# A change to a kernel

A Trainium2 kernel in raw Bass. Each change is traced through the code before it is run; then its result is given, and at the end why.

## The inputs

From the reference program:

~~~python
kernel_name = 'mk_seq_postln_d1_jaxref_r4_5f6fe2'
~~~

The reference program's inputs, by name, type and shape:

~~~text
L0_attn_x: float32 [2, 2048, 256]
L0_attn_Wq: float32 [256, 1024]
L0_attn_Wk: float32 [256, 1024]
L0_attn_Wv: float32 [256, 1024]
L0_attn_Wproj: float32 [1024, 256]
L0_attn_q_rms_w: float32 [64]
L0_attn_k_rms_w: float32 [64]
L0_attn_omega: float32 [16]
L0_attn_u: float32 [16, 64]
L0_ffn_w1_w: float32 [1024, 256]
L0_ffn_w1_s: float32 [1024]
L0_ffn_w2_w: float32 [1024, 256]
L0_ffn_w2_s: float32 [1024]
L0_ffn_h1_w: float32 [1024, 1024]
L0_ffn_h1_s: float32 [1024]
L0_ffn_h2_w: float32 [1024, 1024]
L0_ffn_h2_s: float32 [1024]
L0_ffn_w3_w: float32 [256, 1024]
L0_ffn_w3_s: float32 [256]
~~~

## The kernel

This version passes the check below. Parts that the changes do not touch are left out, as marked.

~~~python
import concourse.bass as bass
from concourse import mybir
from contextlib import ExitStack
F32 = mybir.dt.float32
F32R = mybir.dt.float32r
I32 = mybir.dt.int32
ACT = mybir.ActivationFunctionType
ALU = mybir.AluOpType
AX = mybir.AxisListType
B, T, C = 2, 2048, 256
H, D = 16, 64
HID = 1024
P = 128
TT = T // P
KC = C // P
QB = 512
NQB = T // QB
TQ = QB // P
NEG = -1.0e30
EPS_RMS, EPS_U, EPS_LN = 1e-5, 1e-6, 1e-5
NBIAS = 4
KCOLS = D + NBIAS
CK = 2 * D
CV = CK + 2 * KCOLS
WCOLS = CV + 2 * D
R_BIAS, R_SHIFT = D, 96
VCOLS = D + 2
HEADS = B * H
PAIRS = HEADS // 2
UNITS = [(qb, kt) for qb in range(NQB) for kt in range(TQ * (qb + 1))]
MAXES = [(qt, kc) for qt in range(TT) for kc in range(qt // TQ + 1)]
NU, NM = len(UNITS), len(MAXES)
LAG, LAG_LO = 2, 4
IDENT_MADE = 2
GP_CONSTANTS = 8 + H + 5
E_RING, HI_RING, LO_RING, Q_RING = 3, 4, 3, 3
HT = TT // 2
NXT = TT // 2
NTURN = 2 * NQB
SOFTPLUS_PARTS = 7
ROOT_PARTS = 4
GATE_PARTS = SOFTPLUS_PARTS + 2
def units_to(qb):
    return sum(1 for q, _ in UNITS if q <= qb)
def maxes_to(qb):
    return sum(1 for qt, _ in MAXES if qt // TQ <= qb)
def mode_of(v):
    qb, kt = UNITS[v]
    if kt - TQ * qb >= TQ // 2:
        return "F"
    return "F" if kt < TQ * qb and kt % TQ == TQ - 1 else "P"
MODES = [mode_of(v) for v in range(NU)]
def count_of(modes, u):
    n, v = divmod(u, NU)
    return n * sum(m in modes for m in MODES) + sum(m in modes for m in MODES[:v])
def attention_steps():
    extra = []
    def at(when, *step):
        extra.append((when, len(extra), step))
    for j in range(NXT):
        at(-9.0 + 0.01 * j, "x in", 0, j)
        at(-9.0 + 0.01 * j, "x", 0, j)
        at(H - 3.4 + 0.16 * j, "x in", 1, j)
        at(H - 3.1 + 0.16 * j, "x", 1, j)
    for p in range(PAIRS):
        t0 = 2.0 * p
        at(t0 - 2.60, "load", p)
        at(t0 - 2.05, "weights", p)
        for t in range(TT):
            at(t0 - 1.68 + 0.038 * t, "project", p, t)
        for i in range(4):
            at(t0 - 1.36 + 0.06 * i, "square", p, i)
            at(t0 - 1.28 + 0.06 * i, "sum", p, i)
            at(t0 - 1.07 + 0.04 * i, "square", p, i + 4)
            at(t0 - 1.00 + 0.04 * i, "sum", p, i + 4)
        for i in range(ROOT_PARTS):
            at(t0 - 0.84 + 0.01 * i, "root", p, i)
        at(t0 - 0.78, "gate a", p)
        at(t0 - 0.75, "gate exp", p)
        for i in range(8):
            at(t0 - 0.77 + 0.025 * i, "norm", p, i)
        for i in range(GATE_PARTS):
            at(t0 - 0.72 + 0.02 * i, "gate b", p, i)
        for s in range(2):
            n = 2 * p + s
            first = t0 - 0.46 if s == 0 else t0 + 0.015
            at(first, "bias", n)
            for i in range(5):
                at((t0 - 0.89 if s == 0 else t0 + 0.10) + 0.04 * i, "values in", n, i)
            turns = [first + 0.005 + 0.033 * i for i in range(NTURN)]
            for i, when in enumerate(turns):
                at(when, "turn", n, i)
            start, end = (turns[1] + 0.03, t0 + 0.28) if s == 0 else (t0 + 0.29, t0 + 1.29)
            for v, (qt, kc) in enumerate(MAXES):
                qb = qt // TQ
                when = max(start + (end - start) * v / (NM - 1), turns[2 * qb + 1] + 0.03)
                at(when, "max", n, v)
                if v + 1 == maxes_to(qb):
                    at(when + 0.001, "most", n, qb)
                    at(when + 0.03, "shift", n, qb)
    extra.sort()
    steps, done, twice, turned = [], 0, 0, set()
    def extras(until):
        while extra and extra[0][0] <= until:
            step = extra.pop(0)[2]
            steps.append(step)
            if step[0] == "turn":
                turned.add(step)
    extras(0.0)
    length = [min(TQ, TQ * (qb + 1) - kt) for qb, kt in UNITS]
    for u in range(HEADS * NU + LAG_LO):
        if u < HEADS * NU:
            n, v = divmod(u, NU)
            qb, kt = UNITS[v]
            g = n * NQB + qb
            if kt == 0:
                while twice < min(g + Q_RING, HEADS * NQB) and ("turn", twice // NQB, 2 * (twice % NQB) + 1) in turned:
                    steps.append(("twice", *divmod(twice, NQB)))
                    twice += 1
                assert twice > g
            steps.append(("scores", n, v))
            done += length[v]
        if LAG <= u < HEADS * NU + LAG:
            steps.append(("values", *divmod(u - LAG, NU)))
        if u >= LAG_LO:
            n, v = divmod(u - LAG_LO, NU)
            if MODES[v] != "F":
                steps.append(("values rest", n, v))
        last = u - LAG
        if last >= 0 and last < HEADS * NU:
            n, v = divmod(last, NU)
            qb, kt = UNITS[v]
            if kt == TQ * (qb + 1) - 1:
                steps.append(("take", n, qb))
                if qb == 0 and n:
                    steps.append(("sums", n - 1))
                if qb == 1 and n:
                    steps.append(("sums out", n - 1))
        extras(done / sum(length))
    steps += [("sums", HEADS - 1), ("sums out", HEADS - 1)]
    assert not extra
    return steps
def attention(nc, x, wq, wk, wv, q_rms_w, k_rms_w, omega, u, yt_dram, recip_dram):
    ctx = ExitStack()
    with ctx:
        def sb(name, shape, dt=F32):
            return ctx.enter_context(nc.sbuf_tensor(name, shape, dt))
        def pb(name):
            return ctx.enter_context(nc.psum_tensor(name, [P, 512], F32))
        def sem(name):
            return ctx.enter_context(nc.semaphore(name))
        ident = sb("ident", [P, P])
        ident_r = sb("ident_r", [P, P], F32R)
        mask_kq = sb("mask_kq", [P, P], F32R)
        mask_row = sb("mask_row", [P, QB], mybir.dt.bfloat16)
        xt_hi = sb("xt_hi", [P, KC, T], F32R)
        xt_lo = sb("xt_lo", [P, KC, T], F32R)
        w_in = sb("w_in", [P, KC, WCOLS])
        w_hi = sb("w_hi", [P, KC, WCOLS], F32R)
        w_lo = sb("w_lo", [P, KC, WCOLS], F32R)
        wg = sb("wg", [P, KC, H])
        raw = sb("raw", [P, TT, WCOLS])
        sq = sb("sq", [P, 4, HT, D])
        v_main = [sb(f"v_main{i}", [P, TT, VCOLS], F32R) for i in range(2)]
        v_rest = [sb(f"v_rest{i}", [P, TT, VCOLS], F32R) for i in range(2)]
        v_full = [sb(f"v_full{i}", [P, NQB, TQ // 2, VCOLS]) for i in range(2)]
        x_rows = [sb(f"x_rows{i}", [P, 2, C]) for i in range(2)]
        k_split = [sb(f"k_split{i}", [P, T], F32R) for i in range(2)]
        k_ext = [sb(f"k_ext{i}", [P, T], F32R) for i in range(2)]
        q_ext = [sb(f"q_ext{i}", [P, T], F32R) for i in range(2)]
        q_max = [sb(f"q_max{i}", [P, T], F32R) for i in range(2)]
        q_twice = [sb(f"q_twice{i}", [P, QB], F32R) for i in range(Q_RING)]
        bias = [sb(f"bias{i}", [P, TT, NQB]) for i in range(2)]
        away = sb("away", [P, TT, NQB])
        key_no = sb("key_no", [P, TT])
        e_all = sb("e_all", [P, E_RING, QB])
        e_hi = sb("e_hi", [P, HI_RING, QB], F32R)
        e_lo = sb("e_lo", [P, LO_RING, QB], F32R)
        y_out = sb("y_out", [D + 1, 2, QB])
        sums = sb("sums", [P, 2, TT])
        sumsq = sb("sumsq", [P, 4, TT])
        mean_sq = sb("mean_sq", [P, 4, TT])
        rs = sb("rs", [P, 4, TT])
        root_t = sb("root_t", [P, 4, TT])
        g = sb("g", [P, 8, 2, TT])
        c_hi = sb("c_hi", [P, 2, TT], F32R)
        jc_hi = sb("jc_hi", [P, 2, TT], F32R)
        maxes = sb("maxes", [P, TT, NQB])
        neg_max = sb("neg_max", [P, TT + P // 2])
        shift_rows = sb("shift_rows", [TQ, 2, P], F32R)
        omega_eff = sb("omega_eff", [P, H])
        slopes = sb("slopes", [P, H])
        u_norm = sb("u_norm", [P, 2, H])
        half = sb("half", [P, H])
        one = sb("one", [P, KC])
        rms_in = sb("rms_in", [P, 1, D])
        rms_col = sb("rms_col", [D, 2])
        qk_w = sb("qk_w", [D, 1])
        mask_f = sq[:, 0, 0:2, :].rearrange("p a d -> p (a d)")
        pos = sq[:, 2:4, :, :].rearrange("p i a d -> p (i a d)")
        u_gate = e_all[:, 0:2, :].rearrange("p a (h d) -> p (a h) d", d=D)
        u_sq = raw[:].rearrange("p t c -> p (t c)")[:, 0:H * D].rearrange("p (h d) -> p h d", d=D)
        wk_all = raw[:].rearrange("p t c -> p (t c)")[:, H * D:3 * H * D].rearrange("p (k h d) -> p k h d", k=KC, d=D)
        wk_u = raw[:].rearrange("p t c -> p (t c)")[:, 3 * H * D:5 * H * D].rearrange("p (k h d) -> p k h d", k=KC, d=D)
        ps_s = [pb(f"ps_s{i}") for i in range(2)]
        ps_m = [pb(f"ps_m{i}") for i in range(2)]
        ps_v = [pb(f"ps_v{i}") for i in range(2)]
        ps_p = pb("ps_p")
        ps_t = pb("ps_t")
        s_par = sem("s_par")
        s_wk = sem("s_wk")
        s_cg = sem("s_cg")
        s_cv = sem("s_cv")
        s_ce = sem("s_ce")
        s_pw = sem("s_pw")
        s_const = sem("s_const")
        xr_in = [sem(f"xr_in{i}") for i in range(2)]
        xt_full = sem("xt_full")
        xt_first = sem("xt_first")
        xt_done = sem("xt_done")
        w_load = sem("w_load")
        wg_done = sem("wg_done")
        w_first = sem("w_first")
        w_done = sem("w_done")
        pj_full = sem("pj_full")
        pj_free = sem("pj_free")
        sq_done = sem("sq_done")
        ss_done = sem("ss_done")
        root = sem("root")
        gate = sem("gate")
        gate_e = sem("gate_e")
        v_hi = sem("v_hi")
        v_done = sem("v_done")
        bias_done = sem("bias_done")
        tr_full = sem("tr_full")
        tr_free = sem("tr_free")
        qk_hi = sem("qk_hi")
        k_dup = [[sem(f"k_dup{i}{qb}") for qb in range(NQB)] for i in range(2)]
        q_dup = [sem(f"q_dup{i}") for i in range(Q_RING)]
        mx_full = sem("mx_full")
        mx_free = sem("mx_free")
        nm_done = sem("nm_done")
        row_in = [sem(f"row_in{i}") for i in range(2)]
        st_full = sem("st_full")
        hi_done = sem("hi_done")
        ex_done = sem("ex_done")
        lo_by = {"P": sem("lo_by_gp"), "D": sem("lo_by_dve")}
        pv_hi = sem("pv_hi")
        pv_lo = sem("pv_lo")
        y_done = sem("y_done")
        sums_in = [sem(f"sums_in{i}") for i in range(2)]
        sums_done = sem("sums_done")
        sums_out = [sem(f"sums_out{i}") for i in range(2)]
        y_out_done = [sem(f"y_out_done{i}") for i in range(2)]
        steps = attention_steps()
        turn_no = {step: i for i, step in enumerate(s for s in steps if s[0] in ("turn", "shift"))}
        GATE = 2 + 8 + 14 + 4
        ROOT = 3 + 3 * (ROOT_PARTS - 1)
        def units_before(n, qb):
            return NU * n + units_to(qb)
        def k_cols(s):
            return CK + s * KCOLS
        def bias_cols(i):
            return raw[:, :, CK:CV].rearrange("p t (s c) -> p s t c", s=2)[:, :, :, D + i]
        def first_bank(j):
            return (ps_p, ps_v[0])[j % 2]
        split_units = [u_ for u_ in range(HEADS * NU) if MODES[u_ % NU] != "F"]
        def rest_taken(eng, u_):
            m = MODES[u_ % NU]
            eng.wait_ge(lo_by[m], count_of(m, u_) + 1)
        def take_rest(eng, on, n, v):
            u_ = NU * n + v
            qb, kt = UNITS[v]
            off = max(0, kt - TQ * qb) * P
            i = count_of("PD", u_)
            eng.wait_ge(hi_done, i + 1)
            eng.wait_ge(ex_done, u_ + 1)
            if i >= LO_RING:
                eng.wait_ge(pv_lo, i + 1 - LO_RING)
            on.tensor_tensor(e_lo[:, i % LO_RING, off:QB], e_all[:, u_ % E_RING, off:QB],
                             e_hi[:, i % HI_RING, off:QB].bitcast(F32), ALU.subtract).then_inc(lo_by[MODES[v]], 1)
        block = ctx.enter_context(nc.Block())
        @block.sync
        def _(sp):
            sp.dma_start(rms_in[:, 0, :], k_rms_w.partition_broadcast(P)).then_inc(s_par, 16)
            sp.dma_start(omega_eff[:], omega.partition_broadcast(P)).then_inc(s_par, 16)
            sp.dma_start(u_gate.rearrange("p h d -> p (h d)"), u.rearrange("h d -> (h d)").partition_broadcast(P)).then_inc(s_par, 16)
            sp.dma_start(rms_col[:, 0:1], q_rms_w.rearrange("(d o) -> d o", o=1), allow_slow_non_contiguous=True).then_inc(s_par, 16)
            sp.dma_start(rms_col[:, 1:2], k_rms_w.rearrange("(d o) -> d o", o=1), allow_slow_non_contiguous=True).then_inc(s_par, 16)
            for step in steps:
                if step[0] == "x in":
                    b, j = step[1:]
                    i = NXT * b + j
# ... lines 294 to 350 left out
        def _(gp):
            made = [0]
            def link(ins):
                made[0] += 1
                ins.then_inc(s_cg, 1)
                gp.wait_ge(s_cg, made[0])
# ... lines 357 to 381 left out
            for step in steps:
# ... lines 383 to 400 left out
                if step[0] == "values in":
# ... lines 402 to 411 left out
                    elif i < 4:
                        gp.wait_ge(v_hi, 2 * n + i - 1)
                        nc.gpsimd.tensor_tensor(v_rest[s][:, rows, 0:D], v[:, rows, :], v_main[s][:, rows, 0:D].bitcast(F32), ALU.subtract).then_inc(v_done, 1)
                    else:
                        nc.gpsimd.tensor_tensor(v_full[s][:, :, :, 0:D], v.rearrange("p (g t) d -> p g t d", t=TQ)[:, :, TQ // 2:, :],
                                                one[:, 0:1].unsqueeze(2).unsqueeze(3).broadcast_to([P, NQB, TQ // 2, D]), ALU.mult).then_inc(v_done, 1)
# ... lines 418 to 422 left out
        def _(act):
            nc.scalar.preload_act_table(ACT.Exp)
            def softplus_start():
                act.wait_ge(s_cv, 4)
                nc.scalar.activation(g[:, 1, 0, :], g[:, 0, 0, :], ACT.Exp).then_inc(s_ce, 1)
            for step in steps:
                if step[0] == "x":
                    b, j = step[1:]
                    i = NXT * b + j
                    bank = first_bank(j) if b == 0 else ps_p
                    act.wait_ge(xt_full, i + 1)
                    nc.scalar.activation(xt_hi[:, :, j * 2 * P:(j + 1) * 2 * P],
# ... lines 435 to 437 left out
                if step[0] == "project":
# ... lines 439 to 442 left out
                    if t == 0 and p >= 1:
                        act.wait_ge(gate, GATE * p)
                        act.wait_ge(v_done, 3 * 2 * p)
                        act.wait_ge(bias_done, 2 * p)
                    nc.scalar.activation(raw[:, t, :], ps_p[:, 0:WCOLS], ACT.Copy).then_inc(pj_free, 1)
                if step[0] == "gate exp":
                    p = step[1]
                    act.wait_ge(gate, GATE * p + 2)
                    nc.scalar.activation(g[:, 1, :, :], g[:, 0, :, :], ACT.Exp).then_inc(gate_e, 1)
                if step[0] == "turn":
# ... lines 453 to 456 left out
                    if i % 2 == 0:
                        nc.scalar.activation(k_ext[s][0:KCOLS, cols], ps_t[0:KCOLS, :], ACT.Copy).then_inc(qk_hi, 1)
                    else:
                        nc.scalar.activation(q_max[s][0:D, cols], ps_t[0:D, :], ACT.Copy, scale=qk_w[:, 0:1]).then_inc(qk_hi, 1)
                if step[0] == "scores":
# ... lines 462 to 476 left out
                    if u_ >= E_RING:
                        before = u_ - E_RING
                        if MODES[before % NU] == "F":
                            act.wait_ge(pv_hi, before + 1)
                        else:
                            rest_taken(act, before)
                    nc.scalar.activation(e_all[:, u_ % E_RING, off:QB], ps_s[u_ % 2][:, off:QB], ACT.Exp, bias=by).then_inc(ex_done, 1)
        @block.vector
        def _(dve):
# ... lines 486 to 503 left out
            def link(ins):
                count[0] += 1
                ins.then_inc(s_cv, 1)
                dve.wait_ge(s_cv, count[0])
# ... lines 508 to 548 left out
            for step in steps:
                if step[0] == "x":
                    b, j = step[1:]
                    i = NXT * b + j
                    bank = first_bank(j) if b == 0 else ps_p
                    cols = slice(j * 2 * P, (j + 1) * 2 * P)
                    dve.wait_ge(xt_first, i + 1)
# ... lines 556 to 566 left out
                def glink(ins):
                    gated[0] += 1
                    ins.then_inc(gate, 1)
                    dve.wait_ge(gate, gated[0])
                if step[0] == "sum":
                    p, i = step[1:]
                    dve.wait_ge(sq_done, 8 * p + i + 1)
                    nc.vector.tensor_reduce(sumsq[:, i % 4, i // 4 * HT:(i // 4 + 1) * HT], sq[:, i % 4, :, :], AX.X, ALU.add).then_inc(ss_done, 1)
                if step[0] == "root":
# ... lines 576 to 579 left out
                    def rlink(ins):
                        rooted[0] += 1
                        ins.then_inc(root, 1)
                        dve.wait_ge(root, rooted[0])
                    if i == 0:
                        rlink(nc.vector.tensor_scalar(mean_sq[:], sumsq[:], 1.0 / D, EPS_RMS, ALU.mult, ALU.add))
                        rlink(nc.vector.tensor_scalar(root_t[:].bitcast(I32), mean_sq[:].bitcast(I32), 1, None, ALU.logical_shift_right))
                        rlink(nc.vector.tensor_scalar(rs[:].bitcast(I32), root_t[:].bitcast(I32), -1.0, float(0x5F3759DF), ALU.mult, ALU.add))
                    else:
                        rlink(nc.vector.tensor_tensor(root_t[:], rs[:], rs[:], ALU.mult))
                        rlink(nc.vector.scalar_tensor_tensor(root_t[:], root_t[:], -0.5, mean_sq[:], ALU.mult, ALU.mult))
                        rlink(nc.vector.scalar_tensor_tensor(rs[:], root_t[:], 1.5, rs[:], ALU.add, ALU.mult))
                    if i == ROOT_PARTS - 1:
                        assert rooted[0] == ROOT * (p + 1)
                if step[0] == "gate a":
                    p = step[1]
                    gated = [GATE * p]
                    glink(nc.vector.tensor_tensor(g[:, 6, :, :], bias_cols(0), rs[:, 2:4, :], ALU.mult))
                    glink(nc.vector.scalar_tensor_tensor(g[:, 0, :, :], g[:, 6, :, :], -1.0, g[:, 6, :, :], ALU.mult, ALU.min))
                if step[0] == "norm":
                    p, i = step[1:]
                    col, rows = (0, D, k_cols(0), k_cols(1))[i // 2], slice(i % 2 * HT, (i % 2 + 1) * HT)
                    glink(nc.vector.tensor_tensor(raw[:, rows, col:col + D], raw[:, rows, col:col + D],
                                                  rs[:, i // 2, rows].unsqueeze(2).broadcast_to([P, HT, D]), ALU.mult))
                if step[0] == "gate b":
                    p, i = step[1:]
                    first = p % (H // 2) * 2
# ... lines 607 to 620 left out
                if step[0] == "bias":
                    n = step[1]
                    dve.wait_ge(gate, GATE * (n // 2 + 1))
                    if n >= 2:
                        dve.wait_ge(ex_done, NU * (n - 1))
                    nc.vector.tensor_tensor(bias[n % 2][:], away[:], bias_cols(0)[:, n % 2, :].unsqueeze(2).broadcast_to([P, TT, NQB]),
                                            ALU.mult).then_inc(bias_done, 1)
                if step[0] == "turn":
# ... lines 629 to 632 left out
                    if i % 2 == 0:
                        nc.vector.tensor_tensor(k_split[s][D:P, cols], ps_t[0:D, :], k_ext[s][0:D, cols].bitcast(F32),
                                                ALU.subtract).then_inc(tr_free, 1)
                    else:
                        nc.vector.scalar_tensor_tensor(q_ext[s][0:D, cols], ps_t[0:D, :], qk_w[:, 0:1], q_max[s][0:D, cols].bitcast(F32),
                                                       ALU.mult, ALU.subtract).then_inc(tr_free, 1)
                if step[0] == "max":
# ... lines 640 to 646 left out
                    if kc == qt // TQ:
                        nc.vector.tensor_tensor_reduce(ps_m[m % 2][:, 0:width], ps_m[m % 2][:, 0:width], mask_row[:, QB - width:QB],
                                                       1.0, NEG, ALU.add, ALU.max, maxes[:, qt, kc:kc + 1]).then_inc(mx_free, 1)
                    else:
                        nc.vector.tensor_reduce(maxes[:, qt, kc:kc + 1], ps_m[m % 2][:, 0:width], AX.X, ALU.max).then_inc(mx_free, 1)
                if step[0] == "most":
# ... lines 653 to 682 left out
        def _(pe):
            pe.wait_ge(s_cg, IDENT_MADE)
            for step in steps:
                if step[0] == "x":
                    b, j = step[1:]
                    i = NXT * b + j
                    bank = first_bank(j) if b == 0 else ps_p
                    pe.wait_ge(xr_in[j % 2], 16 * (i // 2 + 1))
                    if b == 1 and j == 0:
                        pe.wait_ge(pj_free, TT * (PAIRS // B))
                    if i >= 2:
                        pe.wait_ge(xt_done, i - 1 if b == 0 else i)
                    for k in range(KC):
                        for t in range(2):
# ... lines 697 to 714 left out
                if step[0] == "turn":
                    n, i = step[1:]
                    s = n % 2
                    if i == 0:
                        pe.wait_ge(gate, GATE * (n // 2 + 1))
                    if turn_no[step]:
                        pe.wait_ge(tr_free, turn_no[step])
# ... lines 722 to 763 left out
                if step[0] == "values":
# ... lines 765 to 774 left out
                    if MODES[v] == "F":
                        pe.wait_ge(ex_done, u_ + 1)
                        nc.tensor.matmul(bank[0:VCOLS, off:QB], v_full[s][:, kt // TQ, kt % TQ - TQ // 2, :], e_all[:, u_ % E_RING, off:QB],
                                         start=False, stop=kt == TQ * (qb + 1) - 1, skip_group_check=True).then_inc(pv_hi, 1)
                    else:
                        i = count_of("PD", u_)
                        pe.wait_ge(hi_done, i + 1)
# ... lines 782 to 794 left out
NTOK = 512
NBLK = B * T // NTOK
OC = HID // P
NT = NTOK // P
STAGES = 4
AR = 4
YR = 3
TURN = 6
def split_sum(nc, out, pairs):
    terms = [(a, c) for (ah, al), (ch, cl) in pairs for a, c in ((ah, ch), (ah, cl), (al, ch))]
    for i, (a, c) in enumerate(terms):
        last = nc.tensor.matmul(out, a, c, start=i == 0, stop=i == len(terms) - 1)
    return last
def stage_target(item, half, table):
    hi, lo, row, narrow = table[item]
    if narrow:
        cut = slice((row + 2 * half) * P, (row + 2 * half + 2) * P)
        return [w[:, :, cut].rearrange("p k (o c) -> p o k c", o=2) for w in (hi, lo)]
    return [w[:, 4 * half:4 * half + 4, row * P:(row + 1) * P] for w in (hi, lo)]
def ffn_up(nc, yt_dram, recip_dram, x, wproj, x1_dram, w1_w, w1_s, w2_w, w2_s, h1_w, h1_s, a_dram):
    ctx = ExitStack()
    with ctx:
        def sb(name, shape, dt=F32):
            return ctx.enter_context(nc.sbuf_tensor(name, shape, dt))
        def pb(name):
            return ctx.enter_context(nc.psum_tensor(name, [P, 512], F32))
        def sem(name):
            return ctx.enter_context(nc.semaphore(name))
# ... lines 823 to 883 left out
        NW = 2 * len(table)
        FIRST = 8
        assert NW == FIRST + 2 * OC
        def over_blocks(eng, first_x, body):
            first_x(0)
            body(0, True, True)
            for i in range(1, NBLK - 1):
                body(i, True, False)
            body(NBLK - 1, False, False)
        block = ctx.enter_context(nc.Block())
        def load_x(sp, i):
            rows = x[i * NTOK:(i + 1) * NTOK, :].rearrange("(t p) c -> p t c", p=P)
            if i > 0:
                sp.wait_ge(x1_out, 16 * i)
            sp.dma_start(x_tok[:], rows).then_inc(x_load, 16)
        def load_y(sp, i, c):
            m = OC * i + c
            if m >= YR:
                sp.wait_ge(ylo_done, m + 1 - YR)
            if m >= 2:
                sp.wait_ge(y_scaled, m - 1)
            tok = slice(i * NTOK % T, i * NTOK % T + NTOK)
            for j in range(2):
                head = i * NTOK // T * H + 2 * c + j
                sp.dma_start(y_in[j * D:(j + 1) * D, m % YR, :], yt_dram[head, 0:D, tok]).then_inc(y_load[m % YR], 16)
                sp.dma_start(r_in[j * D:(j + 1) * D, m % 2, :], recip_dram[head, tok].partition_broadcast(D)).then_inc(y_load[m % YR], 16)
        def store_x1(sp, i):
            rows = x1_dram[bass.ds(i * NTOK, NTOK), :].rearrange("(t p) c -> p t c", p=P)
            sp.wait_ge(xt_full, 2 * (i + 1))
            sp.dma_start(rows, x_tok[:]).then_inc(x1_out, 16)
# ... lines 914 to 956 left out
            def root(i):
                gp.wait_ge(var_done, i + 1)
                nc.gpsimd.tensor_tensor(rs[:, 1, :], rs[:, 0, :], power[:], ALU.pow).then_inc(rs_done, 1)
            def first_x(i):
                for m in range(OC * i, OC * (i + 1)):
                    gp.wait_ge(y_load[m % YR], 64 * (m // YR + 1))
                    nc.gpsimd.tensor_tensor(y_in[:, m % YR, :], y_in[:, m % YR, :], r_in[:, m % 2, :], ALU.mult).then_inc(y_scaled, 1)
                root(i)
            def body(i, more, first):
                if more:
                    first_x(i + 1)
            over_blocks(gp, first_x, body)
        @block.scalar
        def _(act):
# ... lines 971 to 973 left out
            def weights(r):
                act.wait_ge(wt_full, r + 1)
                out = stage_target(r // 2, r % 2, table)[0]
                src = ps_t[r % 2][:].rearrange("p (o k c) -> p o k c", o=2, k=2) if table[r // 2][3] \
                    else ps_t[r % 2][:].rearrange("p (k c) -> p k c", k=4)
                nc.scalar.activation(out, src, ACT.Copy).then_inc(wt_hi, 1)
            act.wait_ge(wp_load, 32)
# ... lines 981 to 984 left out
            def split_y(i, c):
                m = OC * i + c
                act.wait_ge(y_scaled, m + 1)
                if m >= 2:
                    act.wait_ge(y_used, m - 1)
                nc.scalar.activation(y_hi[:, m % 2, :], y_in[:, m % YR, :], ACT.Copy).then_inc(yhi_done, 1)
            def turn_x(i):
                for e in range(2):
                    act.wait_ge(xt_full, 2 * i + e + 1)
                    nc.scalar.activation(x_hi[:, :, 2 * e * P:2 * (e + 1) * P],
                                         ps_t[e][:].rearrange("p (k t) -> p k t", k=KC), ACT.Copy).then_inc(xt_hi, 1)
# ... lines 996 to 1020 left out
            def first_x(i):
                for c in range(OC):
                    split_y(i, c)
                turn_x(i)
            over_blocks(act, first_x, body)
        @block.vector
        def _(dve):
# ... lines 1028 to 1030 left out
            def weights(r):
                dve.wait_ge(wt_hi, r + 1)
                hi, lo = stage_target(r // 2, r % 2, table)
                src = ps_t[r % 2][:].rearrange("p (o k c) -> p o k c", o=2, k=2) if table[r // 2][3] \
                    else ps_t[r % 2][:].rearrange("p (k c) -> p k c", k=4)
                nc.vector.tensor_tensor(lo, src, hi.bitcast(F32), ALU.subtract).then_inc(wt_free, 1)
            def split_y(i, c):
                m = OC * i + c
                dve.wait_ge(yhi_done, m + 1)
                nc.vector.tensor_tensor(y_lo[:, m % 2, :], y_in[:, m % YR, :], y_hi[:, m % 2, :].bitcast(F32), ALU.subtract).then_inc(ylo_done, 1)
# ... lines 1041 to 1070 left out
            def turn_x(i):
                for e in range(2):
                    dve.wait_ge(xt_hi, 2 * i + e + 1)
                    cut = slice(2 * e * P, 2 * (e + 1) * P)
                    nc.vector.tensor_tensor(x_lo[:, :, cut], ps_t[e][:].rearrange("p (k t) -> p k t", k=KC),
                                            x_hi[:, :, cut].bitcast(F32), ALU.subtract).then_inc(xt_free, 1)
# ... lines 1077 to 1089 left out
            def first_x(i):
                for c in range(OC):
                    split_y(i, c)
                normalise_x(i)
                turn_x(i)
# ... lines 1095 to 1098 left out
            def weights(r):
                pe.wait_ge(staged[(r // 2) % STAGES], 16 * (r // 2 // STAGES + 1))
                if r >= 2:
                    pe.wait_ge(wt_free, r - 1)
                for q in range(4):
                    last = nc.tensor.transpose(ps_t[r % 2][:, q * P:(q + 1) * P],
                                               stage[(r // 2) % STAGES][:, (4 * (r % 2) + q) * P:(4 * (r % 2) + q + 1) * P], ident[:])
                last.then_inc(wt_full, 1)
# ... lines 1107 to 1122 left out
            def turn_x(i):
                pe.wait_ge(ln_done, i + 1)
                for e in range(2):
                    pe.wait_ge(xt_free, 2 * i + e + 1)
                    for k in range(KC):
                        for t in range(2):
                            last = nc.tensor.transpose(ps_t[e][:, (2 * k + t) * P:(2 * k + t + 1) * P],
                                                       x_tok[:, 2 * e + t, k * P:(k + 1) * P], ident[:])
                    last.then_inc(xt_full, 1)
# ... lines 1132 to 1160 left out
            def first_x(i):
                for c in range(OC):
                    project_y(i, c)
                turn_x(i)
            over_blocks(pe, first_x, body)
def ffn_down(nc, a_dram, x1_dram, h2_w, h2_s, w3_w, w3_s, out):
    ctx = ExitStack()
    with ctx:
        def sb(name, shape, dt=F32):
            return ctx.enter_context(nc.sbuf_tensor(name, shape, dt))
        def pb(name):
            return ctx.enter_context(nc.psum_tensor(name, [P, 512], F32))
        def sem(name):
            return ctx.enter_context(nc.semaphore(name))
# ... lines 1175 to 1217 left out
        NW = 2 * len(table)
        def over_blocks(eng, split_a, body):
            split_a(0)
            body(0, True, True)
            for i in range(1, NBLK - 1):
                body(i, True, False)
            body(NBLK - 1, False, False)
        def weights_at(o):
            return range(2 * (o + 1), NW if o == OC - 1 else 2 * (o + 2))
        block = ctx.enter_context(nc.Block())
        def load_a(sp, i):
            sp.dma_start(a_in[:], a_dram[:, bass.ds(i * NTOK, NTOK)].rearrange("(k p) n -> p k n", p=P)).then_inc(a_load, 16)
        def sp_body(i, more, first):
            sp = nc.sync
            sp.wait_ge(sum_done, 1 + NT * i)
            sp.dma_start(x_tok[:], x1_dram[bass.ds(i * NTOK, NTOK), :].rearrange("(t p) c -> p t c", p=P)).then_inc(x_load, 16)
            if more:
                sp.wait_ge(alo_done, 1 + OC * (i + 1))
                load_a(sp, i + 1)
            sp.wait_ge(ln_done, i + 1)
            sp.dma_start(out[bass.ds(i * NTOK, NTOK), :].rearrange("(t p) c -> p t c", p=P), y[:]).then_inc(out_done, 16)
        @block.sync
        def _(sp):
            sp.dma_start(scale[:], h2_s.rearrange("(o p) -> p o", p=P), allow_slow_non_contiguous=True).then_inc(par, 16)
            sp.dma_start(scale_out[:], w3_s.partition_broadcast(P)).then_inc(par, 16)
            for i, (w, cut) in enumerate(rows):
                if i >= 2:
                    sp.wait_ge(wt_full, 2 * (i - 1))
                sp.dma_start(stage[i % 2][:], w[cut, :]).then_inc(staged[i % 2], 16)
                if i == 1:
                    load_a(sp, 0)
            over_blocks(sp, lambda i: None, sp_body)
            sp.wait_ge(out_done, 1 + 16 * NBLK)
        @block.gpsimd
        def _(gp):
            nc.gpsimd.memset(power[:], -0.5)
            nc.gpsimd.memset(ident[:], 0.0).then_inc(made, 1)
            gp.wait_ge(made, 1)
            nc.gpsimd.affine_select(out=ident[:], in_=ident[:], compare_op=ALU.not_equal, fill=1.0, base=0,
                                    pattern=[[-1, P]], channel_multiplier=1).then_inc(made, 1)
            def body(i, more, first):
                gp.wait_ge(var_done, i + 1)
                nc.gpsimd.tensor_tensor(rs[:, 1, :], rs[:, 0, :], power[:], ALU.pow).then_inc(rs_done, 1)
            over_blocks(gp, lambda i: None, body)
        @block.scalar
        def _(act):
            act.sem_inc(gelu_done, 2)
            nc.scalar.preload_act_table(ACT.Gelu)
            def weights(r):
                act.wait_ge(wt_full, r + 1)
                nc.scalar.activation(stage_target(r // 2, r % 2, table)[0], ps_t[r % 2][:].rearrange("p (k c) -> p k c", k=4),
                                     ACT.Copy).then_inc(wt_hi, 1)
# ... lines 1270 to 1272 left out
            def split_a(i):
                act.wait_ge(a_load, 16 * (i + 1))
                for k in range(OC):
                    if k == 0:
                        act.wait_ge(l3_full, 1 + OC * i)
                    nc.scalar.activation(a_hi[:, k, :], a_in[:, k, :], ACT.Copy).then_inc(ahi_done, 1)
            def body(i, more, first):
                for o in range(OC):
                    for r in weights_at(o) if first else ():
                        weights(r)
                    act.wait_ge(l3_full, 1 + OC * i + o + 1)
# ... lines 1284 to 1293 left out
        def _(dve):
# ... lines 1295 to 1299 left out
            def weights(r):
                dve.wait_ge(wt_hi, r + 1)
                hi, lo = stage_target(r // 2, r % 2, table)
                nc.vector.tensor_tensor(lo, ps_t[r % 2][:].rearrange("p (k c) -> p k c", k=4), hi.bitcast(F32),
                                        ALU.subtract).then_inc(wt_free, 1)
# ... lines 1305 to 1307 left out
            def split_a(i, tiles=range(OC)):
                for k in tiles:
                    dve.wait_ge(ahi_done, OC * i + k + 1)
                    nc.vector.tensor_tensor(a_lo[:, k, :], a_in[:, k, :], a_hi[:, k, :].bitcast(F32), ALU.subtract).then_inc(alo_done, 1)
            def body(i, more, first):
                for o in range(OC):
                    for r in weights_at(o) if first else ():
                        weights(r)
                    dve.wait_ge(bhi_done, OC * i + o + 1)
# ... lines 1317 to 1350 left out
            def weights(r):
                pe.wait_ge(staged[(r // 2) % 2], 16 * (r // 4 + 1))
                if r >= 2:
                    pe.wait_ge(wt_free, r - 1)
                for q in range(4):
                    last = nc.tensor.transpose(ps_t[r % 2][:, q * P:(q + 1) * P],
                                               stage[(r // 2) % 2][:, (4 * (r % 2) + q) * P:(4 * (r % 2) + q + 1) * P], ident[:])
                last.then_inc(wt_full, 1)
# ... lines 1359 to 1388 left out
def program(nc, a, out):
    yt = nc.dram_tensor("yt", (B * H, D + 1, T), F32, kind="Internal").ap()
    recip = nc.dram_tensor("recip_sums", (B * H, T), F32, kind="Internal").ap()
    x1 = nc.dram_tensor("x1", (B * T, C), F32, kind="Internal").ap()
    hidden = nc.dram_tensor("hidden", (HID, B * T), F32, kind="Internal").ap()
    attention(nc, a["L0_attn_x"], a["L0_attn_Wq"], a["L0_attn_Wk"], a["L0_attn_Wv"], a["L0_attn_q_rms_w"], a["L0_attn_k_rms_w"],
              a["L0_attn_omega"], a["L0_attn_u"], yt, recip)
    ffn_up(nc, yt, recip, a["L0_attn_x"], a["L0_attn_Wproj"], x1, a["L0_ffn_w1_w"], a["L0_ffn_w1_s"], a["L0_ffn_w2_w"], a["L0_ffn_w2_s"],
           a["L0_ffn_h1_w"], a["L0_ffn_h1_s"], hidden)
    ffn_down(nc, hidden, x1, a["L0_ffn_h2_w"], a["L0_ffn_h2_s"], a["L0_ffn_w3_w"], a["L0_ffn_w3_s"], out)
SHAPES = {"L0_attn_x": (B * T, C), "L0_attn_Wq": (C, H * D), "L0_attn_Wk": (C, H * D), "L0_attn_Wv": (C, H * D),
# ... lines 1400 to 1403 left out
def kernel(**inputs):
# ... lines 1405 to 1410 left out
    for name, shape in SHAPES.items():
        a = _np.ascontiguousarray(inputs[name]).reshape(shape)
        arrays[f"in_{name}_dram"] = a
        aps[name] = nc.dram_tensor(f"in_{name}_dram", a.shape, _mybir.dt.from_np(a.dtype), kind="ExternalInput").ap()
    out = nc.dram_tensor("out_0_dram", (B * T, C), _mybir.dt.float32, kind="ExternalOutput").ap()
# ... lines 1416 to 1419 left out
~~~

## The check

Each version is built for the chip and then run in the instruction-level simulator with its race detector on. The run must end, and the outputs must be finite and agree with the reference within bounds. A version can fail by a data race, a semaphore race, a deadlock, NaN or inf, wrong values, a read of memory that it has not written, or a refusal by the build. The simulator fills memory that was never written with NaN and refuses most reads of bytes that still belong to an earlier tile. The race detector takes semaphore waits and drains, with what follows from them, as order. Queue order serves between TensorE's matmuls and transposes, except in the row-tile case below; on another engine it does not order a compute instruction's write after an earlier compute instruction's read, whatever the distance. It also counts as data races, when nothing orders them, two engines on one PSUM bank and 32-partition quadrant, reads included; two matmuls from different row tiles of one tiling mode into one bank and quadrant; and two Pool instructions in which different Q7 cores both read or both write the same 16 partitions, the cores being counted from each operand's start partition. A wait on an engine's compute instruction covers its earlier compute instructions. Most reads of SBUF or PSUM bytes last written under another tensor's name are refused, padding included.

## Change 1, to the kernel above

~~~diff
--- before.py
+++ after.py
@@ -75,12 +75,12 @@
             at(t0 - 1.00 + 0.04 * i, "sum", p, i + 4)
         for i in range(ROOT_PARTS):
             at(t0 - 0.84 + 0.01 * i, "root", p, i)
-        at(t0 - 0.78, "gate a", p)
-        at(t0 - 0.75, "gate exp", p)
+        at(t0 - 0.805, "gate a", p)
+        at(t0 - 0.78, "gate exp", p)
         for i in range(8):
-            at(t0 - 0.77 + 0.025 * i, "norm", p, i)
+            at(t0 - 0.80 + 0.035 * i, "norm", p, i)
         for i in range(GATE_PARTS):
-            at(t0 - 0.72 + 0.02 * i, "gate b", p, i)
+            at(t0 - 0.73 + 0.025 * i, "gate b", p, i)
         for s in range(2):
             n = 2 * p + s
             first = t0 - 0.46 if s == 0 else t0 + 0.015
@@ -90,7 +90,7 @@
             turns = [first + 0.005 + 0.033 * i for i in range(NTURN)]
             for i, when in enumerate(turns):
                 at(when, "turn", n, i)
-            start, end = (turns[1] + 0.03, t0 + 0.28) if s == 0 else (t0 + 0.29, t0 + 1.29)
+            start, end = (turns[1] + 0.03, t0 + 0.46) if s == 0 else (t0 + 0.47, t0 + 1.17)
             for v, (qt, kc) in enumerate(MAXES):
                 qb = qt // TQ
                 when = max(start + (end - start) * v / (NM - 1), turns[2 * qb + 1] + 0.03)
~~~

### Trace

1. Hunks.
 - Hunk 1 retimes "gate a" (-0.78 to -0.805), "gate exp" (-0.75 to -0.78), "norm" (from -0.77 step 0.025 to -0.80 step 0.035) and "gate b" (from -0.72 step 0.02 to -0.73 step 0.025). It touches `g`, `raw`, `rs`, and semaphores `gate` and `gate_e`.
 - Hunk 2 retimes the "max" steps: s=0 ends at t0+0.46 instead of t0+0.28; s=1 runs t0+0.47 to t0+1.17. "most" and "shift" follow. It touches `maxes`, `neg_max`, `ps_m`, `ps_t`, `shift_rows`, and `turn_no`.
 No instruction, shape or buffer is new; only the order of the shared list `steps` changes.

2. Is `rs` ready before "gate a"? Root parts sit at -0.84, -0.83, -0.82, -0.81. "gate a" at -0.805 follows the last. Each `rlink` ends in `dve.wait_ge(root, rooted[0])`, so the write of `rs` has completed. The last "sum" is at -1.00+0.12 = -0.88, before root 0. That order holds.

3. Does `gated = [GATE * p]` still come before its first use, and is `GATE * p + 2` still reached by the two "gate a" instructions? Norm 0 is at -0.80, after -0.805, so the first two increments for p=0 are 1 and 2. ACT's `act.wait_ge(gate, GATE * p + 2)` therefore covers the write of `g[:, 0]`. Norm 0 increments to 3 before "gate exp" in the list, as before the change, but the wait is a threshold and norm writes `raw`, not `g`.

4. Could "gate b" precede the exponential? Gate b 0 is at -0.73, gate exp at -0.78. A wait on `gate_e` in gate b would find its producer earlier in the list; the body of gate b is only partly printed. ACT's gate exp depends only on DVE's gate a, so no cycle forms.

5. Totals: norm runs -0.80 to -0.80+0.245 = -0.555; gate b runs -0.73 to -0.73+0.20 = -0.53. The last gate b still ends the chain, as before (-0.595 against -0.56). The near tie at -0.555 between norm 7 and gate b 7 only swaps two chained steps. The chain total remains 28 = GATE. "bias" at -0.46 and PE's turn 0 wait `GATE * (n // 2 + 1)`, and all 28 links precede both. Waits on `gate` for p+1 come much later.

6. Hunk 2, s=0 deadlines. Lengths per query block are 10, 26, 42, 58 of 136, so scores for blocks 0 to 3 begin at t0 + 0, 0.0735, 0.265, 0.5735. `maxes_to` gives 4, 12, 24, 40. Start is -0.46+0.038+0.03 = -0.392, span 0.852. Last maxes: v=3 at -0.326, v=11 at -0.152, v=23 at 0.1105, v=39 at 0.46. Shifts: -0.296, -0.122, 0.1405, 0.49. Each precedes its block's scores; the tightest is 0.49 against 0.5735. The extras up to 78/136 are emitted before the first unit of block 3. PE therefore does not reach a score whose shift lies behind it in its own queue.

7. s=1 deadlines. Its head starts at t0+1. Span 0.70: last maxes at 0.524, 0.667, 0.883, 1.17; shifts 0.03 later, the last 1.20 against scores at 1.5735. Its turns end at t0+0.251, before 0.47, so the inputs of each max exist. The s=0 maxes are also after their turns: block 1 starts at -0.305 and turn 3 is at -0.356.

8. Do heads mix in the `ps_m` ring? The s=0 last max (0.46) precedes the s=1 first (0.47), so a running number over heads stays in order. Pair p+1 starts at t0+1.608, after 1.20.

9. Shift of s=0 block 3 at 0.49 now follows two s=1 maxes (0.47, 0.488) instead of one. Those write `maxes[:, 0, 0:1]` and `maxes[:, 1, 0:1]`; "most" for block 3, for qt 12 to 15, is at 0.461. The next "most", a possible overwriter of `neg_max`, is at 0.525, still after the shift. Most/shift alternation is unbroken.

10. `ps_t` shares turns and shifts. The block 2 shift at 0.1405 lands among the s=1 turns, as it did at 0.034. `turn_no` is rebuilt from `steps`, and PE waits `tr_free` by that number, so the interleave is counted.

11. Reuse of `q_max[0]` and `k_ext[0]`: the next s=0 turns are at t0+1.54, far after 0.49. For s=1 they are at t0+2.02, after 1.17. `twice` depends on turns, which are unmoved. The last extra is at 31.20, so `assert not extra` holds.

12. Weighing: every retimed step keeps its producer ahead and its overwriter behind. The riskiest is the s=0 block 3 shift, closed by 0.49 < 0.5735; the norm/gate chain is closed by `dve.wait_ge(gate, gated[0])`. Hidden waits in "most", "shift" and gate b leave small doubt. A pass is expected.

Verdict before the run: it passes the check (chance of passing: 90 in 100).

### Result

The version passed the check.

## Why change 1 passed

A near version deadlocked:

~~~text
DeadlockException: Deadlock detected!
simulate(): machine quiescent with 21 timeline(s) still parked — deadlock:
  Core 0: DVE waits for PE, PE waits for DVE.
  Core 0: DVE is stuck at I-13699 (EventSemaphore, just before kernel.py:648): mx_full (Sem140) is 32 and must be >= 41. PE I-20079 (Matmult, kernel.py:735) would add 1, but PE is stuck at it; 1247 more instructions would add to it.
  Core 0: PE is stuck at I-20079 (Matmult, kernel.py:735): mx_free (Sem141) is 32 and must be >= 39. DVE I-45686 (ISA, kernel.py:648) would add 1, but comes 2 instructions after I-13699, where DVE is stuck; 1247 more instructions would add to it.
[cut]
~~~

From that version to this one:

~~~diff
--- before.py
+++ after.py
@@ -91,5 +91,5 @@
             for i, when in enumerate(turns):
                 at(when, "turn", n, i)
-            start, end = (turns[1] + 0.03, t0 + 0.46) if s == 0 else (t0 + 0.29, t0 + 1.10)
+            start, end = (turns[1] + 0.03, t0 + 0.46) if s == 0 else (t0 + 0.47, t0 + 1.17)
             for v, (qt, kc) in enumerate(MAXES):
                 qb = qt // TQ
~~~

The easiest place to break was the order of "max" steps between the two heads of a pair. DVE and PE walk the one list `steps` in order, and the products go through `ps_m[m % 2]`, with `mx_full` and `mx_free` counting over all heads. The line that sets `m` is left out; the message fits `m = 40 * n + v`. So every max of head 2p must stand before the first of head 2p+1.

Here they do. The s=0 maxes end at t0 + 0.46, from `(turns[1] + 0.03, t0 + 0.46)`, and the s=1 maxes start at t0 + 0.47.

The near version kept 0.46 but started s=1 at t0 + 0.29. The s=0 maxes are 0.852/39 apart from t0 - 0.392, so v = 0 to 31, or 32 of them, precede 0.29. Next comes max 40. DVE waits for `mx_full` 41, and PE's matmul for it waits for `mx_free` 39. Both semaphores stand at 32, as the message prints. The eight missing s=0 maxes lie behind the waits on both queues, so neither moves. The rule, that a threshold numbered by head needs steps in head order, comes from the code and the message.

The trace in hindsight. Step 8 decided it: "the s=0 last max (0.46) precedes the s=1 first (0.47), so a running number over heads stays in order". The near version's 32 against 41 and 39 bears out that numbering, which the step took without the left-out line that sets `m`. Step 12 ranks the block 3 shift as riskiest, with a margin of about 0.08, while the head order has a margin of 0.01 and is what broke in the near version.

Steps 4, 5 and 9 rested partly on left-out bodies of "gate b", "most" and "shift". The pass settles those doubts for this simulator run only; a chip run is not run.

To carry over. When steps of two heads are retimed in one list that several engines follow, and their semaphore thresholds are numbered head by head, check that the last step of the first head still sorts before the first step of the second.
